# A change to a kernel

A Trainium2 kernel in raw Bass. Each change is traced through the code before it is run; then its result is given, and at the end why.

## The inputs

From the reference program:

~~~python
kernel_name = 'mk_lm_tower_d2_tok_ids512_r4_0eac89'
~~~

The reference program's inputs, by name, type and shape:

~~~text
x: int32 [8, 1024]
L0_tok_bin_embeddings: float32 [51, 128]
L0_tok_w1: float32 [1, 128]
L0_tok_b1: float32 [128]
L0_tok_w2: float32 [128, 128]
L0_tok_b2: float32 [128]
L0_attn_ln1_g: float32 [128]
L0_attn_ln1_b: float32 [128]
L0_attn_ln2_g: float32 [128]
L0_attn_ln2_b: float32 [128]
L0_attn_time_decay: float32 [128]
L0_attn_tm_q: float32 [1, 1, 128]
L0_attn_tm_k: float32 [1, 1, 128]
L0_attn_tm_v: float32 [1, 1, 128]
L0_attn_tm_g: float32 [1, 1, 128]
L0_attn_Wq: float32 [128, 128]
L0_attn_Wk: float32 [128, 128]
L0_attn_Wv: float32 [128, 128]
L0_attn_Wg: float32 [128, 128]
L0_attn_Wo: float32 [128, 128]
L0_attn_rms_scale: float32 [128]
L0_attn_W1: float32 [512, 128]
L0_attn_W2: float32 [128, 512]
L0_ffn_Wr: float32 [128, 8]
L0_ffn_W1: float32 [8, 128, 512]
L0_ffn_b1: float32 [8, 512]
L0_ffn_W2: float32 [8, 512, 128]
L0_ffn_b2: float32 [8, 128]
L1_attn_Lambda_re: float32 [128, 64]
L1_attn_Lambda_im: float32 [128, 64]
L1_attn_P: float32 [128, 64, 2]
L1_attn_B: float32 [128, 64, 2]
L1_attn_C: float32 [128, 64, 2]
L1_attn_D: float32 [128]
L1_attn_log_step: float32 [128]
L1_ffn_gate_w: float32 [4, 128]
L1_ffn_thr_w: float32 [1, 128]
L1_ffn_fc1_w: float32 [4, 128, 128]
L1_ffn_lora_A: float32 [4, 128, 16]
L1_ffn_lora_B: float32 [4, 16, 128]
L1_ffn_fc2_w: float32 [4, 128, 128]
~~~

## The kernel

This version passes the check below. Parts that the changes do not touch are left out, as marked.

~~~python
import numpy as np
import concourse.bass as bass
from concourse import mybir
from contextlib import ExitStack
F32 = mybir.dt.float32
I32 = mybir.dt.int32
U32 = mybir.dt.uint32
ALU = mybir.AluOpType
ACT = mybir.ActivationFunctionType
AX = mybir.AxisListType
P = 128
BATCH, SEQ, D = 8, 1024, 128
TILES = SEQ // P
NT = BATCH * TILES
TOK = BATCH * SEQ
HALF = 512
BINS = 51
class Steps:
    def __init__(self, eng, sem, i=0, per=0):
        self.eng, self.sem, self.base, self.per, self.n = eng, sem, i * per, per, 0
    def link(self, ins):
        ins.then_inc(self.sem, 1)
        self.n += 1
        self.eng.wait_ge(self.sem, self.base + self.n)
# ... lines 25 to 28 left out
    def __init__(self, nc, ctx, tag, banks=None):
        self.nc, self.ctx, self.tag, self.banks, self.used, self.sems = nc, ctx, tag, banks, 0, []
        ctx.callback(USED.extend, self.sems)
    def sb(self, name, shape, dt=F32):
        return self.ctx.enter_context(self.nc.sbuf_tensor(f"{self.tag}_{name}", shape, dt))
    def ps(self, shape=(P, HALF)):
        bank = self.banks[:, self.used, 0:int(np.prod(shape[1:]))]
# ... lines 36 to 39 left out
    def sem(self, name):
        self.sems.append(self.nc.alloc_semaphore(f"{self.tag}_{name}"))
        return self.sems[-1]
# ... lines 43 to 63 left out
def guess_root(nc, act, dst, var, s_out, s_act, n):
    nc.scalar.activation(dst[:, :], var[:, :], ACT.Ln).then_inc(s_act, 1)
    act.wait_ge(s_act, n + 1)
    nc.scalar.activation(dst[:, :], dst[:, :], ACT.Exp, scale=-0.5).then_inc(s_out, 1)
def refine_root(nc, st, r, var, tmp):
    TT = nc.vector.tensor_tensor
# ... lines 70 to 81 left out
def row_stats(nc, k, stats, mean, rstd, tag):
    with ExitStack() as ctx:
        m = Mem(nc, ctx, tag, k["banks"])
        var, sq = m.sb("var", [P, NT]), m.sb("sq", [P, NT])
        s_dve, s_var, s_guess, s_act = m.sem("dve"), m.sem("var"), m.sem("guess"), m.sem("act")
        with nc.Block() as block:
            @block.vector
            def _(dve):
                st = Steps(dve, s_dve)
                merge_stats(nc, st, stats[:, :, :], mean[:, :], sq[:, :], var[:, :]).then_inc(s_var, 1)
# ... lines 92 to 98 left out
def load_constants(nc, w, k):
    with ExitStack() as ctx:
        m = Mem(nc, ctx, "ld", k["banks"])
        s_in, s_ps, s_cp = m.sem("in"), m.sem("turned"), m.sem("copied")
# ... lines 103 to 119 left out
        with nc.Block() as block:
            @block.sync
            def _(sp):
                j = 0
                for src, n in loads:
                    sp.dma_start(raw[0:src.shape[0], j:j + n, :], src).then_inc(s_in, 16)
                    j += n
                sp.wait_ge(s_id, 4)
                sp.dma_start(k["bins"][0:BINS, 0:P], w["L0_tok_bin_embeddings"]).then_inc(s_in, 16)
                sp.dma_start(k["bins"][64:64 + BINS, P:2 * P], w["L0_tok_bin_embeddings"]).then_inc(s_in, 16)
                sp.wait_ge(s_in, 16 * (len(loads) + nvec + 2))
            @block.scalar
            def _(act):
                for j, n in enumerate(vectors):
                    nc.scalar.dma_start(raw[j:j + 1, len(jobs), :], w[n].rearrange("(a c) -> a c", a=1)).then_inc(s_in, 16)
                for j, n in enumerate(tms):
                    nc.scalar.dma_start(raw[len(vectors) + j:len(vectors) + j + 1, len(jobs), :],
                                        w[n].rearrange("a b c -> (a b) c")).then_inc(s_in, 16)
# ... lines 138 to 149 left out
            def _(pe):
                pe.wait_ge(s_id, 5)
                pe.wait_ge(s_in, 16 * (len(loads) + nvec + 2))
# ... lines 153 to 157 left out
            def _(dve):
                for j, (n, dst) in enumerate(every):
                    dve.wait_ge(s_ps, j + 1)
                    nc.vector.tensor_copy(dst, rows[j % 2][:, 0:n]).then_inc(s_cp, 1)
def embed_tokens(nc, w, k, H, stats):
    with ExitStack() as ctx:
# ... lines 164 to 181 left out
        inv = [m.sb(f"inv{u}", [P, 4]) for u in range(2)]
# ... lines 183 to 186 left out
        s_in, s_f, s_w, s_wc = m.sem("in"), m.sem("float"), m.sem("weights"), m.sem("wcopied")
# ... lines 188 to 190 left out
        s_dve, s_dve2 = m.sem("dve"), m.sem("dve2")
        NG = TOK // HALF
        with nc.Block() as block:
            @block.sync
            def _(sp):
                sp.dma_start(til_i[:, :], w["x"].rearrange("b (t c) -> (b t) c", c=P)).then_inc(s_in, 16)
                sp.dma_start(w1[:, :], w["L0_tok_w1"].rearrange("a c -> c a")).then_inc(s_in, 16)
                sp.dma_start(w2[:, :], w["L0_tok_w2"]).then_inc(s_in, 16)
                sp.dma_start(b2[:, :], w["L0_tok_b2"].rearrange("(c a) -> c a", a=1)).then_inc(s_in, 16)
                x = w["x"].rearrange("b (t c) -> (b t) c", t=1).rearrange("(a b) c -> a (b c)", a=1)
                for c in range(4):
                    part = slice(TOK // 4 * c, TOK // 4 * c + TOK // 4)
                    sp.dma_start(tok[:, part], x[:, part].broadcast_to([P, TOK // 4])).then_inc(s_tok[c], 16)
            @block.tensor
            def _(pe):
                pe.wait_ge(s_f, 1)
# ... lines 207 to 242 left out
            def _(act):
# ... lines 244 to 249 left out
                def keep_turned(g, u):
                    act.wait_ge(s_pT, g + 1)
                    nc.scalar.copy(pT[u][:, :], pp[u][:, 0:2 * P]).then_inc(s_pTc, 1)
                def keep(g, u):
                    act.wait_ge(s_emb, g + 1)
                    nc.scalar.copy(H[:, bass.ds(g * 4, 4), :], pe_[u][:, :].rearrange("p (s d) -> p s d", s=4)).then_inc(s_out, 1)
                act.wait_ge(s_in, 64)
# ... lines 257 to 273 left out
            def _(dve):
# ... lines 275 to 277 left out
                dve.wait_ge(s_in, 64)
                nc.vector.tensor_copy(til_f[:, :], til_i[:, :]).then_inc(s_f, 1)
# ... lines 280 to 287 left out
                def shift(g, u):
# ... lines 289 to 293 left out
                    nc.vector.tensor_tensor(ex[u][:, :, 1:BINS], ex[u][:, :, 1:BINS], spread(mx[u][:, :], BINS - 1),
                                            ALU.subtract).then_inc(s_sub, 1)
# ... lines 296 to 321 left out
    k["banks"] = m.ctx.enter_context(nc.psum_tensor("banks", [P, 8, HALF], F32))
# ... lines 323 to 333 left out
NL = len(LEVELS)
NEAR = LEVELS[-1]
UNIT = 2 * P
# ... lines 337 to 347 left out
def double_stats(nc, k, stats, mean, rstd, rstd2):
    with ExitStack() as ctx:
        m = Mem(nc, ctx, "dst", k["banks"])
        var, sq, var2 = (m.sb(n, [P, NT]) for n in ("var", "sq", "var2"))
        s_dve, s_var, s_out = m.sem("dve"), m.sem("var"), m.sem("guess")
        s_act = m.sem("act")
        TT, TS = nc.vector.tensor_tensor, nc.vector.tensor_scalar
# ... lines 355 to 379 left out
def attention(nc, w, k, H, X2, mean, rstd, stats):
    with ExitStack() as ctx:
# ... lines 382 to 400 left out
        kc, qc = m.sb("kc", [P, NL, SEQ // 2]), m.sb("qc", [P, NL, SEQ // 2])
# ... lines 402 to 412 left out
        PS = k["banks"]
# ... lines 414 to 423 left out
        with nc.Block() as block:
            @block.sync
            def _(sp):
                for dst, src in ((see, "c_see"), (heads, "c_heads"), (pick, "c_pick"), (up, "c_up"), (down, "c_down")):
                    sp.dma_start(dst[:, :], w[src]).then_inc(S["in"], 16)
                sp.wait_ge(S["in"], 80)
            @block.gpsimd
            def _(pool):
                TT = nc.gpsimd.tensor_tensor
                def mix(b, first):
                    pool.wait_ge(S["hs"], 2 * b + 2)
                    TT(diff, hs[:, 1:SEQ + 1], hs[:, 0:SEQ], ALU.subtract).then_inc(S["diff"], 1)
                    pool.wait_ge(S["ssv"], b + 1)
                    TT(root[:, :], ssv[:, :], half[:, :], ALU.pow).then_inc(S["root"], 1)
                def operands(b, first):
# ... lines 439 to 447 left out
                    ins.then_inc(S["kc"], 1)
# ... lines 449 to 458 left out
            def _(act):
# ... lines 460 to 476 left out
                def operands(b, first):
                    act.wait_ge(S["v"], b + 1)
                    nc.scalar.copy(flat(v), two_banks(2)).then_inc(S["vsb"], 1)
                    act.wait_ge(S["vT"], b + 1)
                    nc.scalar.copy(vT[:, :], two_banks(6)).then_inc(S["vTsb"], 1)
# ... lines 482 to 487 left out
                    for n, (name, b0, lo, hi) in enumerate((("vc01", 2, 0, 2), ("vc23", 6, 2, 4), ("vc4", 0, 4, 5))):
                        act.wait_ge(S[name], b + 1)
                        nc.scalar.copy(vc[:, lo:hi, :, :].rearrange("p a b c -> p (a b c)"), two_banks(b0, HALF * (hi - lo))).then_inc(S["vcsb"], 1)
                    act.wait_ge(S["kt"], b + 1)
                    nc.scalar.copy(flat(kendT), two_banks(2, P * (TILES - 1))).then_inc(S["ktsb"], 1)
# ... lines 493 to 504 left out
            def _(pe):
# ... lines 506 to 601 left out
                def values(k_):
                    g, (lo, hi) = k_ // 2, STEP[k_ % 2]
                    dst = PS[:, 4 + g // 2, UNIT * (g % 2):UNIT * (g % 2) + UNIT]
# ... lines 605 to 611 left out
                def core(b, first, last):
                    pe.wait_ge(S["kc"], b + 1)
# ... lines 614 to 656 left out
            def _(dve):
                TT, TS, STT = nc.vector.tensor_tensor, nc.vector.tensor_scalar, nc.vector.scalar_tensor_tensor
                def mix_part(st, b, k_):
                    if k_ == 0:
                        for t in range(TILES):
                            n = b * TILES + t
                            TS(X2[:, n, :], H[:, n, :], mean[:, bass.ds(n, 1)], rstd[:, bass.ds(n, 1)], ALU.subtract, ALU.mult)
                            ins = TS(xn[:, t, :], H[:, n, :], mean[:, bass.ds(n, 1)], rstd2[:, bass.ds(n, 1)], ALU.subtract, ALU.mult)
# ... lines 665 to 750 left out
                def add_out(b):
# ... lines 752 to 756 left out
                    for t in range(TILES):
                        nc.vector.bn_stats(stats[:, b * TILES + t, :], X2[:, b * TILES + t, :])
# ... lines 759 to 782 left out
def mlp(nc, w, k, H, X2, mean, rstd, stats, acc):
    with ExitStack() as ctx:
# ... lines 785 to 789 left out
        pf = [m.ps() for f in range(4)]
        po = [m.ps((P, 4, P)) for u in range(2)]
        s_xn, s_turned, s_h, s_up, s_gelu, s_down, s_out = (m.sem(n) for n in ("xn", "turned", "h", "up", "gelu", "down", "out"))
        s_dve = m.sem("dve")
        s_acc = [m.sem(f"acc{u}") for u in range(2)]
        reset_used(nc)
        G = NT // 4
        acc_v = acc.rearrange("(n p) c -> p n c", p=P)
        with nc.Block() as block:
            @block.sync
            def _(sp):
                for g, u, first, last, lead in pairs(sp, G):
                    sp.wait_ge(s_out, g + 1)
                    sp.dma_start(acc_v[:, bass.ds(g * 4, 4), :], H[:, bass.ds(g * 4, 4), :]).then_inc(s_acc[u], 16)
# ... lines 804 to 806 left out
            def _(dve):
                def normalise(g, u):
                    after(dve, s_turned, g - 1)
                    for t in range(4):
                        n = g * 4 + t
                        ins = nc.vector.tensor_scalar(xn[u][:, t, :], X2[:, n, :], mean[:, bass.ds(n, 1)], rstd[:, bass.ds(n, 1)],
                                                      ALU.subtract, ALU.mult)
                    ins.then_inc(s_xn, 1)
                def add(g, u):
                    st = Steps(dve, s_dve, g, 1)
                    c = bass.ds(g * 4, 4)
                    st.link(nc.vector.tensor_tensor(H[:, c, :], H[:, c, :], X2[:, c, :], ALU.add))
                    dve.wait_ge(s_down, g + 1)
                    nc.vector.tensor_tensor(H[:, c, :], H[:, c, :], po[u][:, :, :], ALU.add).then_inc(s_out, 1)
                    dve.wait_ge(s_out, g + 1)
                    for t in range(4):
                        nc.vector.bn_stats(stats[:, g * 4 + t, :], H[:, g * 4 + t, :])
                    st.close()
                normalise(0, 0)
                for g, u, first, last, lead in pairs(dve, G):
                    if not last:
                        normalise(g + 1, 1 - u)
# ... lines 829 to 832 left out
            def _(act):
# ... lines 834 to 837 left out
                for g, u, first, last, lead in pairs(act, G):
                    for f in range(4):
                        act.wait_ge(s_up, 4 * g + f + 1)
                        nc.scalar.activation(hid[u][:, f, :], pf[f][:, :], ACT.Gelu).then_inc(s_gelu, 1)
# ... lines 842 to 844 left out
            def _(pe):
# ... lines 846 to 851 left out
                def up(g, u):
                    pe.wait_ge(s_h, g + 1)
                    for f in range(4):
                        after(pe, s_gelu, 4 * g + f - 3)
                        nc.tensor.matmul(pf[f][:, :], k["W1T"][:, P * f:P * f + P], hT[u][:, :], start=True, stop=True).then_inc(s_up, 1)
# ... lines 857 to 879 left out
def moe_route(nc, w, k, H, mean, rstd, rows, lists, load_next):
    with ExitStack() as ctx:
        m = Mem(nc, ctx, "rt", k["banks"])
        Wr = m.sb("Wr", [P, EXPERTS])
        before, ids, iota = m.sb("before", [P, P]), m.sb("ids", [P, 2 * NT]), m.sb("iota", [P, P])
# ... lines 885 to 887 left out
        EN = lambda n, dt=F32: m.sb(n, [P, EXPERTS, NT], dt)
        lg, below, mask, eq, pref, tot = EN("lg"), EN("below"), EN("mask"), EN("eq"), EN("pref"), EN("tot")
        expo, prob = EN("expo"), m.sb("prob", [P, NT, EXPERTS])
        part, blk = EN("part"), EN("blk")
# ... lines 892 to 905 left out
        pa, pb, pc, pd = m.ps(), m.ps(), m.ps(), m.ps()
# ... lines 907 to 911 left out
        s_in, s_pe, s_dve, s_act, s_dve2, s_cnt, s_mask, s_dve3 = (m.sem(n) for n in (
            "in", "pe", "dve", "act", "dve2", "cnt", "mask", "dve3"))
# ... lines 914 to 918 left out
        with nc.Block() as block:
            @block.sync
            def _(sp):
                for dst, src in ((Wr, "L0_ffn_Wr"), (before, "c_before"), (ids, "c_ids"), (iota, "c_iota")):
                    sp.dma_start(dst[:, :], w[src]).then_inc(s_in, 16)
# ... lines 924 to 929 left out
                sp.wait_ge(s_in, 64)
            @block.vector
            def _(dve):
                def normalise(g, u):
                    after(dve, s_turned, g - 1)
                    after(dve, s_row[u], 8 * (g - u))
                    for t in range(4):
                        n = g * 4 + t
                        ins = nc.vector.tensor_scalar(xn[u][:, t, :], H[:, n, :], mean[:, bass.ds(n, 1)], rstd[:, bass.ds(n, 1)],
                                                      ALU.subtract, ALU.mult)
                    ins.then_inc(s_xn, 1)
                dve.wait_ge(s_in, 64)
# ... lines 942 to 944 left out
                normalise(0, 0)
                for g, u, first, last, lead in pairs(dve, G):
                    if not last:
                        normalise(g + 1, 1 - u)
# ... lines 949 to 951 left out
            def _(act):
                for g, u, first, last, lead in pairs(act, G):
                    act.wait_ge(s_turned, g + 1)
                    nc.scalar.copy(xT[u][:, :], pt[u][:, :]).then_inc(s_xT, 1)
# ... lines 956 to 974 left out
        with nc.Block() as block:
            @block.tensor
            def _(pe):
                pe.wait_ge(s_dve, 1)
                nc.tensor.transpose(pa[0:EXPERTS, 0:P], mx[:, :], k["ident"][:, :]).then_inc(s_pe, 1)
                pe.wait_ge(s_dve, 3)
                nc.tensor.matmul(pb[:, 0:EXPERTS], k["ones"][0:EXPERTS, :], dg[:, :], start=True, stop=True).then_inc(s_pe, 1)
                pe.wait_ge(s_dve, 5)
# ... lines 983 to 986 left out
                pe.wait_ge(s_dve2, 1)
                nc.tensor.matmul(pa[:, 0:EXPERTS], k["ones"][:, :], cnt[:, :], start=True, stop=True)
                nc.tensor.matmul(pc[:, :], before[:, :], flat(eq), start=True, stop=True)
                nc.tensor.matmul(pd[:, :], k["ones"][:, :], flat(eq), start=True, stop=True).then_inc(s_pe, 1)
                pe.wait_ge(s_dve2, 2)
# ... lines 992 to 994 left out
            def _(act):
                act.wait_ge(s_dve, 4)
                nc.scalar.activation(flat(expo), flat(below), ACT.Exp, scale=-1.0).then_inc(s_act, 1)
            @block.vector
            def _(dve):
                st = Steps(dve, s_dve)
# ... lines 1001 to 1007 left out
                st.link(nc.vector.tensor_tensor(below[:, :, :], spread(mx[:, :], NT), lg[:, :, :], ALU.subtract))
# ... lines 1009 to 1033 left out
                nc.vector.tensor_reduce(cnt[:, :], mask[:, :, :], AX.X, ALU.add).then_inc(s_dve2, 1)
                dve.wait_ge(s_pe, 4)
                nc.vector.tensor_scalar(need[:, :], pa[:, 0:EXPERTS], -1.0, float(CAP), ALU.mult, ALU.add)
                def ahead(within, whole):
# ... lines 1038 to 1041 left out
                    st.link(nc.vector.tensor_tensor(flat(pref), flat(pref), flat(tot), ALU.subtract))
                    st.link(nc.vector.tensor_tensor(flat(pref), flat(pref), within, ALU.add))
                ahead(pc[:, :], pd[:, :])
                st.link(nc.vector.tensor_tensor(pref[:, :, :], pref[:, :, :], spread(need[:, :], NT), ALU.is_lt))
                st.link(nc.vector.tensor_tensor(eq[:, :, :], eq[:, :, :], pref[:, :, :], ALU.mult))
                nc.vector.tensor_tensor(mask[:, :, :], mask[:, :, :], eq[:, :, :], ALU.add).then_inc(s_dve2, 1)
# ... lines 1048 to 1053 left out
                nc.vector.tensor_copy(flat(part), flat(parti))
                st.link(nc.vector.tensor_copy(flat(blk), flat(blki)))
            @block.sync
            def _(sp):
                sp.wait_ge(s_dve, 7)
                sp.dma_start(rows_v[:, :, P:ROW], prob[:, :, :]).then_inc(s_in, 16)
                sp.wait_ge(s_in, 80)
                sp.wait_ge(s_next, 16 * 13)
        with nc.Block() as block:
# ... lines 1063 to 1092 left out
            def _(act):
                for e, u, first, last, lead in pairs(act, EXPERTS):
                    for c in range(CH):
                        after(act, s_onep, CH * e + c - 1)
                        nc.scalar.copy(wide[c % 2][:, :, :], spread(part[:, e, bass.ds(8 * c, 8)], P)).then_inc(s_wide, 1)
# ... lines 1098 to 1107 left out
def moe_experts(nc, w, k, rows, acc, lists):
    with ExitStack() as ctx:
# ... lines 1110 to 1122 left out
        pf = [m.ps() for f in range(4)]
# ... lines 1124 to 1144 left out
        with nc.Block() as block:
# ... lines 1146 to 1156 left out
            def _(pool):
# ... lines 1158 to 1161 left out
                for e in range(-3, EXPERTS):
# ... lines 1163 to 1172 left out
                    for c in range(NBLK):
                        nc.gpsimd.indirect_dma_start(acc, bass.IndirectOffsetOnAxis(ap=lists[:, e, c:c + 1], axis=0), y[e % 2][:, c, :], None,
# ... lines 1175 to 1197 left out
            def _(act):
                def keep_turned(e, u):
                    for h in range(2):
                        act.wait_ge(s_turned, 2 * e + h + 1)
                        nc.scalar.copy(selT[h][:, :], pt[h][:, :]).then_inc(s_selT, 1)
                keep_turned(0, 0)
                for e, u, first, last, lead in pairs(act, EXPERTS):
                    act.wait_ge(s_wt, e + 1)
                    for h in range(2):
                        for f in range(4):
                            act.wait_ge(s_up, 8 * e + 4 * h + f + 1)
                            nc.scalar.activation(hid[h][:, f, :], pf[f][:, :], ACT.Gelu, bias=bs[u][:, f:f + 1]).then_inc(s_gelu, 1)
# ... lines 1210 to 1212 left out
            def _(pe):
# ... lines 1214 to 1220 left out
                def up(e, u):
                    pe.wait_ge(s_w[u], (e - u) * 24 + 48)
                    for h in range(2):
                        pe.wait_ge(s_selT, 2 * e + h + 1)
                        for f in range(4):
                            after(pe, s_gelu, 8 * e + 4 * h + f - 3)
                            nc.tensor.matmul(pf[f][:, :], W1[u][:, P * f:P * f + P], selT[h][:, :], start=True, stop=True).then_inc(s_up, 1)
# ... lines 1228 to 1244 left out
def ffn(nc, w, k, H, mean, rstd, out):
    with ExitStack() as ctx:
# ... lines 1247 to 1265 left out
        pf = [m.ps() for e in range(2)]
        po = [m.ps((P, 4, D)) for u in range(2)]
        s_in, s_t, s_tc, s_dve = m.sem("in"), m.sem("t"), m.sem("tc"), m.sem("dve")
        (s_xn, s_turned, s_xT, s_fc1, s_hid, s_low, s_lowc, s_gate, s_gatec, s_exp, s_weight, s_wide, s_wT, s_wl, s_o, s_y, s_dve2) = (m.sem(n) for n in (
            "xn", "turned", "xT", "fc1", "hid", "low", "lowc", "gate", "gatec", "exp", "weight", "wide", "wT", "wl", "o", "y", "dve2"))
# ... lines 1271 to 1273 left out
        with nc.Block() as block:
            @block.sync
            def _(sp):
                for e in range(FEXP):
                    sp.dma_start(raw[:, e, :], w["L1_ffn_fc2_w"][e]).then_inc(s_in, 16)
                sp.dma_start(raw[0:FEXP * LORA, 4, :], w["L1_ffn_lora_B"].rearrange("e r o -> (e r) o")).then_inc(s_in, 16)
                sp.dma_start(raw[0:FEXP, 5, :], w["L1_ffn_gate_w"]).then_inc(s_in, 16)
                sp.dma_start(raw[FEXP:FEXP + 1, 5, :], w["L1_ffn_thr_w"]).then_inc(s_in, 16)
                sp.dma_start(Ar[:, :, :], w["L1_ffn_lora_A"].rearrange("e h r -> h e r")).then_inc(s_in, 16)
                sp.wait_ge(s_in, 128)
            @block.tensor
            def _(pe):
                pe.wait_ge(s_in, 128)
# ... lines 1287 to 1296 left out
            def _(dve):
# ... lines 1298 to 1301 left out
                dve.wait_ge(s_in, 128)
# ... lines 1303 to 1308 left out
        with nc.Block() as block:
            @block.vector
            def _(dve):
                def normalise(g, u):
                    after(dve, s_turned, g - 1)
                    for t in range(4):
                        n = g * 4 + t
                        ins = nc.vector.tensor_scalar(xn[u][:, t, :], H[:, n, :], mean[:, bass.ds(n, 1)], rstd[:, bass.ds(n, 1)],
                                                      ALU.subtract, ALU.mult)
                    ins.then_inc(s_xn, 1)
                def logits(g, u):
                    st = Steps(dve, s_dve, g, 1)
                    dve.wait_ge(s_gate, g + 1)
                    st.link(nc.vector.tensor_reduce(t4[u][:, :], pg[:, :, 0:FEXP], AX.X, ALU.max))
                    nc.vector.tensor_tensor(lg[u][:, :, 0:FEXP], pg[:, :, 0:FEXP], spread(t4[u][:, :], FEXP), ALU.subtract)
                    nc.vector.tensor_copy(lg[u][:, :, FEXP:FEXP + 1], pg[:, :, FEXP:FEXP + 1]).then_inc(s_gatec, 1)
                    st.close()
                def weigh(g, u):
                    st = Steps(dve, s_dve2, g, 8)
# ... lines 1328 to 1334 left out
                    st.link(TT(e_, e_, spread(g_, FEXP), ALU.subtract))
# ... lines 1336 to 1345 left out
                def add(g, u):
                    dve.wait_ge(s_o, g + 1)
                    after(dve, s_store[u], 8 * (g - u))
                    nc.vector.tensor_tensor(yo[u][:, :, :], H[:, bass.ds(g * 4, 4), :], po[u][:, :, :], ALU.add).then_inc(s_y, 1)
                normalise(0, 0)
                for g, u, first, last, lead in pairs(dve, G):
                    if not first:
                        logits(g - 1, 1 - u)
                    if not last:
                        normalise(g + 1, 1 - u)
# ... lines 1356 to 1373 left out
            def _(act):
                def keep_turned(g, u):
                    act.wait_ge(s_turned, g + 1)
                    nc.scalar.copy(xT[u][:, :], pt[:, :]).then_inc(s_xT, 1)
                def relu(g, u, experts):
                    for e in experts:
                        act.wait_ge(s_fc1, FEXP * g + e + 1)
                        nc.scalar.activation(hid[u][:, e, :], pf[e % 2][:, :], ACT.Relu).then_inc(s_hid, 1)
# ... lines 1382 to 1386 left out
                def keep_low(g, u):
                    act.wait_ge(s_low, g + 1)
                    after(act, s_o, g - 1)
                    nc.scalar.copy(low[u][:, :], pl[:, :]).then_inc(s_lowc, 1)
# ... lines 1391 to 1403 left out
            def _(pe):
# ... lines 1405 to 1410 left out
                def hidden(g, u):
                    pe.wait_ge(s_xT, g + 1)
                    for e in range(FEXP):
                        after(pe, s_hid, FEXP * g + e - 1)
                        nc.tensor.matmul(pf[e % 2][:, :], k["fc1T"][:, e, :], xT[u][:, :], start=True, stop=True).then_inc(s_fc1, 1)
# ... lines 1416 to 1460 left out
NF = 8
COMPLEX = range(2, NF)
# ... lines 1463 to 1470 left out
def ssm_tables():
# ... lines 1472 to 1481 left out
    fwd, inv = [], []
    F = freqs()
    for c in range(NF):
        for wt_ in range(2):
# ... lines 1486 to 1493 left out
            fwd += mats
# ... lines 1495 to 1498 left out
            inv += [IC, IS] + ([-IS] if c in COMPLEX else [])
    f32 = lambda a: np.ascontiguousarray(a, dtype=np.float32)
    return {"c_tau2": f32(np.tile((tau.reshape(-1) ** 2), (P, 1))), "c_tau": f32(tau_cols), "c_halves": f32(halves),
            "c_kcos": f32((np.cos(ang) * wt).transpose(1, 0, 2)), "c_ksin": f32((-np.sin(ang) * wt).transpose(1, 0, 2)),
            "c_alt": f32(((-1.0) ** np.arange(P))[None] / SEQ),
            "c_fwd": f32(np.array(fwd).transpose(1, 0, 2)), "c_inv": f32(np.array(inv).transpose(1, 0, 2))}
def matrix_at():
    at, n = {}, 0
    for c in range(NF):
        for h in range(2):
# ... lines 1509 to 1514 stand in the diff
            "rs": m.sb("rs", [2, 64]), "Drow": m.sb("Drow", [1, P]),
            "tau2": m.sb("tau2", [P, HALF]), "tau": m.sb("tau", [P, 12]), "halves": m.sb("halves", [P, 4]), "alt": m.sb("alt", [1, P]),
            "kcos": m.sb("kcos", [P, LQ, SEQ // 2]), "ksin": m.sb("ksin", [P, LQ, SEQ // 2])}
def load_ssm_inputs(sp, w, b, sem):
# ... lines 1519 to 1522 left out
    sp.dma_start(b["rs"][:, :], w["L1_attn_log_step"].rearrange("(a p) -> a p", a=2)).then_inc(sem, 16)
    sp.dma_start(b["Drow"][:, :], w["L1_attn_D"].rearrange("(a p) -> a p", a=1)).then_inc(sem, 16)
    for n in ("tau2", "tau", "halves", "alt"):
# ... lines 1526 to 1532 stand in the diff
        NA = 9
        rsT, sb_ = m.sb("rsT", [64, 2]), m.sb("sbc", [64, 2, 64])
# ... lines 1535 to 1543 left out
        late = [m.sb(f"late{j}", [P, 4, HALF]) for j in range(3)]
        sqr, guess, R = ([t[:, u, :] for u in range(4)] for t in late)
        A, B = ([W2[:, 32 * j + 16 * u:32 * j + 16 * u + 16, :, :].rearrange("p n a s -> p (n a s)").rearrange("p (h s) -> p h s", s=8)
                 for u in range(2)] for j in range(2))
        KP = [late[u][:, :, :].rearrange("p (a b) (c d) -> p a b c d", a=2, c=4) for u in range(2)]
# ... lines 1549 to 1555 stand in the diff
        two = lambda n: [m.sem(f"{n}{u}") for u in range(2)]
        s_guess, s_R = [m.sem(f"guess{u}") for u in range(2)], [m.sem(f"R{u}") for u in range(4)]
        s_S, s_Sc, s_act2, s_dve5 = two("S"), two("Sc"), m.sem("act2"), m.sem("dve5")
        flat = lambda t: t[:, :, :].rearrange("p a b -> p (a b)")
# ... lines 1560 to 1573 stand in the diff
                pe.wait_ge(s_dve, 2)
                I64 = k["ident"][0:64, 0:64]
                nc.tensor.transpose(pa[:, 64:128], sb_[:, :, :].rearrange("p a b -> p (a b)"), I64)
# ... lines 1577 to 1582 left out
                pe.wait_ge(s_dve, PRODUCTS_READY)
# ... lines 1584 to 1596 left out
                for t in range(4):
                    c = slice(P * t, P * t + P)
                    for q in range(LQ):
                        dst = (pc, pd)[q // 2][:, c]
                        nc.tensor.matmul(dst, kcos[:, q, c], PQ[:, q, 0, :], start=(q % 2 == 0), stop=False, skip_group_check=True)
                        ins = nc.tensor.matmul(dst, ksin[:, q, c], PQ[:, q, 1, :], start=False, stop=(q == 3), skip_group_check=True)
                        if q == 1:
                            nc.tensor.matmul(dst, alt[:, :], p512[:, :], start=False, stop=True, skip_group_check=True)
                ins.then_inc(s_pe, 1)
            @block.scalar
            def _(act):
                act.wait_ge(s_dve, 1)
                nc.scalar.activation(rsT[:, :], rsT[:, :], ACT.Exp).then_inc(s_act, 1)
                nc.scalar.preload_act_table_set("natural_log_exp_and_others")
                act.wait_ge(s_dve, SQUARE_READY)
# ... lines 1612 to 1627 left out
            def _(dve):
                st = Steps(dve, s_dve)
# ... lines 1630 to 1644 left out
                TT(mr[:, :], t1[:, 0, 0, :], t1[:, 0, 1, :], ALU.subtract)
# ... lines 1646 to 1657 left out
                st.link(TT(ci, t1[:, :, 1, :], t2[:, :, 1, :], ALU.subtract))
                st.link(TT(WW[:, 2], WW[:, 2], over(ns), MUL))
                assert st.n == PRODUCTS_READY
                def times(out, x, yr, yi, conj):
                    TT(t1[:, :, :, :], WW[:, x], over(yr), MUL)
                    st.link(TT(t2[:, :, :, :], WW[:, x], over(yi), MUL))
                    TT(WW[:, out, :, 0, :], t1[:, :, 0, :], t2[:, :, 1, :], ALU.add if conj else ALU.subtract)
                    st.link(TT(WW[:, out, :, 1, :], t1[:, :, 1, :], t2[:, :, 0, :], ALU.subtract if conj else ALU.add))
# ... lines 1666 to 1678 left out
                def reciprocals(i):
                    s5 = Steps(dve, s_dve5, i, 2)
                    for v in range(2):
# ... lines 1682 to 1687 left out
                        for n in range(TILES_EACH // 2):
                            n = i * TILES_EACH + v * (TILES_EACH // 2) + n
                            nc.vector.bn_stats(stats[:, n, :], H[:, n, :])
# ... lines 1691 to 1712 left out
                for v in range(LQ // 2):
# ... lines 1714 to 1735 left out
                    TT(a0, a0, a1, ALU.subtract)
# ... lines 1737 to 1744 left out
                    st.link(TT(a6, a6, a7, ALU.subtract))
                    TT(a1, a1, a5, MUL)
                    st.link(TT(a6, a6, a5, MUL))
                    for u in range(2):
                        TT(a1[:, u], kr[4 * u], a1[:, u], ALU.subtract)
                    for u in range(2):
                        ins = TT(a6[:, u], ki[4 * u], a6[:, u], ALU.subtract)
                    st.link(ins)
                    TT(a0[:, :, 0], a1[:, :, 0], a1[:, :, 1], ALU.add)
                    st.link(TT(a0[:, :, 1], a6[:, :, 0], a6[:, :, 1], ALU.subtract))
# ... lines 1755 to 1757 left out
                        STT(out=out(0), in0=unpair(a0[:, u, 1, :]), scalar=NT_(q), in1=unpair(a0[:, u, 0, :]), op0=MUL, op1=ALU.add)
                        ins = STT(out=out(1), in0=unpair(a0[:, u, 0, :]), scalar=T(q), in1=unpair(a0[:, u, 1, :]), op0=MUL, op1=ALU.add)
                    if v < LQ // 2 - 1:
# ... lines 1761 to 1775 stand in the diff
        names = "s02 d02 s13 d13 f0 f4 r1 n1 r3 n3".split()
        Y = {n: m.sb(n, [P, 2 * W_]) for n in names}
        KA, KB = m.sb("KA", [P, NF, 2, P]), m.sb("KB", [P, NF, P])
        dc = m.sb("dc", [P, 1])
        T1 = [m.sb(f"T1{u}", [P, 2, NB, P]) for u in range(2)]
        T2 = [m.sb(f"T2{u}", [P, 2, NB, P]) for u in range(2)]
        YF = m.sb("YF", [P, NF, 2, W_])
        Z = [m.sb(f"Z{j}", [P, 2 * W_]) for j in range(8)]
        F = [m.sb(f"F{j}", [P, 2 * W_]) for j in range(6)]
# ... lines 1785 to 1791 stand in the diff
        inputs = {0: ("f0", None), 1: ("f4", None), 2: ("r1", "n1"), 3: ("r1", "n1"), 4: ("d02", "d13"), 5: ("d02", "d13"),
                  6: ("r3", "n3"), 7: ("r3", "n3")}
        results = [((0,), 0), ((1,), 0), ((2, 3), 0), ((2, 3), 1), ((4, 5), 0), ((4, 5), 1), ((6, 7), 0), ((6, 7), 1)]
        def split(x, nb, st):
            y = {n: Y[n][:, 0:2 * nb * P] for n in names}
# ... lines 1797 to 1806 left out
        def forward(c, dst, nb):
            a, b = inputs[c]
            terms = [(0, a), (1, b)] if b else [(0, a)]
            for part in range(2):
# ... lines 1811 to 1834 stand in the diff
                        if j >= 4:
                            pe.wait_ge(s_zc, 8 * i + j - 3)
                        elif not isinstance(i, int):
                            pe.wait_ge(s_zc, 8 * (i - 1) + j + 5)
                        for h in range(2):
                            n = 0
                            for c in cs_:
                                for src, mat in (((0, 0), (1, 1)), ((0, 2), (1, 0)))[kind]:
                                    ins = nc.tensor.matmul(pz[j % 4][:, W_ * h:W_ * h + W_], inv[:, at[c, h] + mat, :], YF[:, c, src, :],
# ... lines 1844 to 1846 left out
                def spectrum(i):
                    pe.wait_ge(s_y, i + 1)
                    for c in range(NF):
                        if c >= 4:
                            pe.wait_ge(s_used, NF * i + c - 3)
                        elif not isinstance(i, int):
                            pe.wait_ge(s_used, NF * (i - 1) + c + 5)
                        forward(c, lambda p_: pf[c % 4][:, W_ * p_:W_ * p_ + W_], NB).then_inc(s_tile, 1)
                spectrum(0)
                pe.wait_ge(s_inv, 16)
                for i in passes(pe, BATCH // NB - 1):
                    back(i)
                    spectrum(i + 1)
# ... lines 1860 to 1865 stand in the diff
                    for j in range(8):
                        act.wait_ge(s_z, 8 * i + j + 1)
                        nc.scalar.copy(Z[j][:, :], pz[j % 4][:, :]).then_inc(s_zc, 1)
            @block.gpsimd
            def _(pool):
                for i in passes(pool, BATCH // NB):
                    for c in range(NF):
                        pool.wait_ge(s_used, NF * i + c + 1)
                        u = c % 2
                        o = lambda p_: YF[:, c, p_, :].rearrange("p (b h) -> p b h", b=NB)
# ... lines 1876 to 1878 left out
            def _(dve):
                def inputs_of(i, again=True):
                    s2 = Steps(dve, s_dve2, i, 1)
                    if again:
                        normalise(i)
                    dve.wait_ge(s_xu, i + 1)
                    split(lambda j: xu[:, j].rearrange("p w b h -> p (w b h)"), NB, s2).then_inc(s_y, 1)
                    s2.close()
                def normalise(i):
                    for b in range(NB):
                        for t in range(TILES):
# ... lines 1890 to 1913 stand in the diff
                        dve.wait_ge(s_prod, NF * i + c - 1)
                    elif not isinstance(i, int):
                        dve.wait_ge(s_prod, NF * (i - 1) + c + 7)
                    u = c % 2
                    src = pf[c % 4][:, :].rearrange("p (c b h) -> p c b h", c=2, b=NB)
                    TT(T1[u][:, :, :, :], src, KA[:, c, :, :].unsqueeze(2).broadcast_to([P, 2, NB, P]), MUL)
                    TT(T2[u][:, :, :, :], src, KB[:, c, :].unsqueeze(1).unsqueeze(1).broadcast_to([P, 2, NB, P]), MUL).then_inc(s_used, 1)
                def outputs(i, part, s3):
                    z0, z4, r1, i1, r2, i2, r3, i3 = (z[:, :] for z in Z)
                    sA, dA, sr, dr, si, di = (F[n][:, :] for n in range(6))
                    if part == 0:
# ... lines 1925 to 1928 left out
                    if part == 1:
# ... lines 1930 to 1932 left out
                    if part == 2:
# ... lines 1934 to 1936 left out
                    if part == 3:
# ... lines 1938 to 1940 left out
                    if part == 4:
                        TT(z0, z0, sr, ADD)
                        TT(z4, z4, di, SUB)
                    if part == 5:
                        STT(out=r1, in0=r3, scalar=C8, in1=r1, op0=MUL, op1=ADD)
                        s3.link(STT(out=i1, in0=i3, scalar=-C8, in1=i1, op0=MUL, op1=ADD))
                    if part in (6, 7):
                        for j in (0, 1) if part == 6 else (2, 3):
                            y = (z0, r1, z4, i1)[j]
                            for b in range(NB):
                                dst = H[:, bass.ds((i * NB + b) * TILES + 2 * j, 2), :]
                                ins = TT(dst, dst, y.rearrange("p (w b h) -> p w b h", w=2, b=NB)[:, :, b, :], ADD)
                        if part == 7:
                            s3.link(ins)
# ... lines 1955 to 1961 stand in the diff
                    s3 = Steps(dve, s_dve3, i, 4)
                    inputs_of(i + 1)
                    for c in range(NF):
# ... lines 1965 to 1968 left out
                for c in range(NF):
# ... lines 1970 to 1972 left out
def tower(nc, w, out):
    USED.clear()
    rows = nc.dram_tensor("rows", (TOK, ROW), F32).ap()
    acc = nc.dram_tensor("acc", (TOK, D), F32).ap()
    with ExitStack() as ctx:
        m = Mem(nc, ctx, "all")
        k = constants(nc, m)
        H = m.sb("H", [P, NT, D])
        mean, rstd = m.sb("mean", [P, NT]), m.sb("rstd", [P, NT])
        stats = m.sb("stats", [P, NT, 6])
        load_constants(nc, w, k)
        embed_tokens(nc, w, k, H, stats)
        with ExitStack() as ctx2:
            X2 = Mem(nc, ctx2, "x2").sb("X2", [P, NT, D])
            attention(nc, w, k, H, X2, mean, rstd, stats)
            row_stats(nc, k, stats, mean, rstd, "st_mlp")
# ... lines 1989 to 2003 stand in the diff
    import numpy as _np
    import concourse.bacc as _bacc
    from concourse import mybir as _mybir
# ... lines 2007 to 2017 left out
~~~

## The check

Each version is built for the chip and then run in the instruction-level simulator with its race detector on. The run must end, and the outputs must be finite and agree with the reference within bounds. A version can fail by a data race, a semaphore race, a deadlock, NaN or inf, wrong values, a read of memory that it has not written, or a refusal by the build. The simulator fills memory that was never written with NaN and refuses most reads of bytes that still belong to an earlier tile.

## Change 1, to the kernel above

~~~diff
--- before.py
+++ after.py
@@ -1509,6 +1509,7 @@
             at[c, h] = n
             n += 3 if c in COMPLEX else 2
     return at, n
+EARLY = matrix_at()[0][4, 0]
 def ssm_inputs(m):
     return {"rl": m.sb("rl", [64, 2, P]),
             "r3": m.sb("r3", [64, 3, 2 * P]),
@@ -1526,7 +1527,7 @@
         sp.dma_start(b[n][:, :], w["c_" + n]).then_inc(sem, 16)
     for n in ("kcos", "ksin"):
         sp.dma_start(b[n][:, :, :], w["c_" + n]).then_inc(sem, 16)
-def ssm_kernel(nc, w, k, Kt, b, H, acc, stats):
+def ssm_kernel(nc, w, k, Kt, b, H, acc, stats, fwd_early):
     rl, r3, rs, Drow, tau2, tau, halves, alt, kcos, ksin = (b[n] for n in "rl r3 rs Drow tau2 tau halves alt kcos ksin".split())
     with ExitStack() as ctx:
         m = Mem(nc, ctx, "sk", k["banks"])
@@ -1549,7 +1550,7 @@
         tmp = ([late[2][:, j, :].rearrange("p (u a b) -> p u a b", u=2, a=2) for j in range(4)]
                + [WW[:, j].rearrange("p v c n -> p (v c n)").rearrange("p (u a b) -> p u a b", u=2, a=2) for j in range(4)])
         PQ = m.sb("PQ", [P, LQ, 2, P])
-        odd = m.sb("odd", [P, 4 * P])
+        odd = late[0][:, 0, :]
         pa, pb, pc, pd = m.ps(), m.ps(), m.ps(), m.ps()
         ps = [m.ps((P, LQ, 64)) for u in range(2)]
         s_pe, s_dve, s_act, s_k = m.sem("pe"), m.sem("dve"), m.sem("act"), m.sem("k")
@@ -1560,14 +1561,17 @@
         CHUNKS = 4
         per = NT // CHUNKS
         s_H = [m.sem(f"H{c}") for c in range(CHUNKS)]
+        s_early = m.sem("early")
         acc_v = acc.rearrange("(n p) c -> p n c", p=P)
         with nc.Block() as block:
             @block.sync
             def _(sp):
                 for c in range(CHUNKS):
                     sp.dma_start(H[:, per * c:per * c + per, :], acc_v[:, per * c:per * c + per, :]).then_inc(s_H[c], 16)
+                sp.dma_start(fwd_early[:, :, :], w["c_fwd"][:, 0:EARLY, :]).then_inc(s_early, 16)
                 for c in range(CHUNKS):
                     sp.wait_ge(s_H[c], 16)
+                sp.wait_ge(s_early, 16)
             @block.tensor
             def _(pe):
                 nc.tensor.transpose(pa[0:64, 0:2], rs[:, :], k["ident"][0:2, 0:2]).then_inc(s_pe, 1)
@@ -1761,15 +1765,16 @@
                         st.link(ins)
                 ins.then_inc(s_k, 1)
                 dve.wait_ge(s_pe, 4)
-                st.link(nc.vector.tensor_copy(odd[:, :], pd[:, :]))
-                TT(Kt[:, 0:4, :].rearrange("p a b -> p (a b)"), pc[:, :], odd[:, :], ALU.add)
-                st.link(TT(Kt[:, 4:8, :].rearrange("p a b -> p (a b)"), pc[:, :], odd[:, :], ALU.subtract))
+                st.link(nc.vector.tensor_copy(odd, pd[:, :]))
+                TT(Kt[:, 0:4, :].rearrange("p a b -> p (a b)"), pc[:, :], odd, ALU.add)
+                st.link(TT(Kt[:, 4:8, :].rearrange("p a b -> p (a b)"), pc[:, :], odd, ALU.subtract))
                 st.link(TT(Kt[0:1, 0, :], Kt[0:1, 0, :], Drow[:, :], ALU.add))
-def ssm_convolve(nc, w, k, H, mean, rstd, Kt, stats):
+def ssm_convolve(nc, w, k, H, mean, rstd, Kt, stats, fwd_early):
     with ExitStack() as ctx:
         m = Mem(nc, ctx, "sc", k["banks"])
         at, NM = matrix_at()
-        fwd, inv = m.sb("fwd", [P, NM, P]), m.sb("inv", [P, NM, P])
+        fwd_late, inv = m.sb("fwd_late", [P, NM - EARLY, P]), m.sb("inv", [P, NM, P])
+        fwd = lambda n: fwd_early[:, n, :] if n < EARLY else fwd_late[:, n - EARLY, :]
         NB = 2
         W_ = NB * P
         xu = m.sb("xu", [P, 4, 2, NB, P])
@@ -1785,7 +1790,7 @@
         pf = [m.ps() for j in range(4)]
         pz = [m.ps() for j in range(4)]
         s_inv, s_xu = m.sem("inv"), m.sem("xu")
-        s_in, s_f, s_kf, s_dve, s_dve2, s_kc = m.sem("in"), m.sem("f"), m.sem("kf"), m.sem("dve"), m.sem("dve2"), m.sem("kc")
+        s_in, s_f, s_kf, s_dve, s_dve2, s_ka = m.sem("in"), m.sem("f"), m.sem("kf"), m.sem("dve"), m.sem("dve2"), m.sem("ka")
         s_y, s_tile, s_used, s_z, s_zc, s_h, s_prod, s_dve3 = (m.sem(n) for n in ("y", "tile", "used", "z", "zc", "h", "prod", "dve3"))
         TT, MUL, ADD, SUB = nc.vector.tensor_tensor, ALU.mult, ALU.add, ALU.subtract
         STT = nc.vector.scalar_tensor_tensor
@@ -1811,24 +1816,26 @@
                 n = 0
                 for h in range(2):
                     for j, name in terms:
-                        ins = nc.tensor.matmul(dst(part), fwd[:, at[c, h] + part + j, :], Y[name][:, h * nb * P:(h + 1) * nb * P],
+                        ins = nc.tensor.matmul(dst(part), fwd(at[c, h] + part + j), Y[name][:, h * nb * P:(h + 1) * nb * P],
                                                start=(n == 0), stop=(n == 2 * len(terms) - 1), skip_group_check=True)
                         n += 1
             return ins
+        def spectrum_part(c, part):
+            return pz[2 * part + c // 4][:, P * (c % 4):P * (c % 4) + P]
         with nc.Block() as block:
             @block.sync
             def _(sp):
-                sp.dma_start(fwd[:, :, :], w["c_fwd"]).then_inc(s_in, 16)
+                sp.dma_start(fwd_late[:, :, :], w["c_fwd"][:, EARLY:NM, :]).then_inc(s_in, 16)
                 sp.dma_start(inv[:, :, :], w["c_inv"]).then_inc(s_inv, 16)
                 sp.wait_ge(s_inv, 16)
             @block.tensor
             def _(pe):
-                pe.wait_ge(s_in, 16)
                 pe.wait_ge(s_kf, 1)
                 for c in range(NF):
-                    ins = forward(c, lambda p_: pf[c // 2][:, P * (2 * (c % 2) + p_):P * (2 * (c % 2) + p_) + P], 1)
+                    if c == 4:
+                        pe.wait_ge(s_in, 16)
+                    ins = forward(c, lambda p_: spectrum_part(c, p_), 1)
                 ins.then_inc(s_f, 1)
-                pe.wait_ge(s_kc, 1)
                 def back(i):
                     pe.wait_ge(s_prod, NF * i + NF)
                     for j, (cs_, kind) in enumerate(results):
@@ -1860,6 +1867,11 @@
                 back(BATCH // NB - 1)
             @block.scalar
             def _(act):
+                act.wait_ge(s_f, 1)
+                for c in range(NF):
+                    for j in range(2 if c else 1):
+                        ins = nc.scalar.copy(KA[:, c, j, :], spectrum_part(c, 0))
+                ins.then_inc(s_ka, 1)
                 for i in passes(act, BATCH // NB):
                     if not isinstance(i, int):
                         act.wait_ge(s_h, i)
@@ -1890,24 +1902,19 @@
                             n = (i * NB + b) * TILES + t
                             ins = nc.vector.tensor_scalar(xu[:, t // 2, t % 2, b, :], H[:, n, :], mean[:, bass.ds(n, 1)], rstd[:, bass.ds(n, 1)], SUB, MUL)
                     ins.then_inc(s_xu, 1)
-                normalise(0)
                 st = Steps(dve, s_dve)
                 st.link(nc.vector.memset(dc[:, :], 1.0))
                 st.link(nc.vector.memset(dc[0:1, :], 0.0))
                 split(lambda j: Kt[:, 2 * j:2 * j + 2, :].rearrange("p a b -> p (a b)"), 1, st).then_inc(s_kf, 1)
+                normalise(0)
                 dve.wait_ge(s_f, 1)
-                for c in range(NF):
-                    src = lambda p_: pf[c // 2][:, P * (2 * (c % 2) + p_):P * (2 * (c % 2) + p_) + P]
-                    nc.vector.tensor_copy(KA[:, c, 0, :], src(0))
-                    if c:
-                        nc.vector.tensor_copy(KA[:, c, 1, :], src(0))
-                        ins = nc.vector.tensor_copy(KB[:, c, :], src(1))
-                    else:
-                        ins = nc.vector.tensor_scalar(KB[:, c, :], src(1), dc[:, 0:1], None, MUL)
-                st.link(ins)
+                inputs_of(0, again=False)
+                nc.vector.tensor_scalar(KB[:, 0, :], spectrum_part(0, 1), dc[:, 0:1], None, MUL)
+                for c in range(1, NF):
+                    nc.vector.tensor_copy(KB[:, c, :], spectrum_part(c, 1))
+                dve.wait_ge(s_ka, 1)
                 st.link(nc.vector.tensor_scalar(KA[:, 0, 1, :], KA[:, 0, 0, :], dc[:, 0:1], None, MUL))
-                nc.vector.tensor_copy(KA[0:1, 0, 1, :], pf[0][0:1, P:2 * P]).then_inc(s_kc, 1)
-                dve.wait_ge(s_kc, 1)
+                st.link(nc.vector.tensor_copy(KA[0:1, 0, 1, :], spectrum_part(0, 1)[0:1, :]))
                 def products(i, c):
                     dve.wait_ge(s_tile, NF * i + c + 1)
                     if c >= 2:
@@ -1955,7 +1962,6 @@
                             for n in range(NB * TILES):
                                 ins = nc.vector.bn_stats(stats[:, i * (NB * TILES) + n, :], H[:, i * (NB * TILES) + n, :])
                             ins.then_inc(s_h, 1)
-                inputs_of(0, again=False)
                 for c in range(NF):
                     products(0, c)
                 for i in passes(dve, BATCH // NB - 1):
@@ -1989,15 +1995,16 @@
             mlp(nc, w, k, H, X2, mean, rstd, stats, acc)
         row_stats(nc, k, stats, mean, rstd, "st_moe")
         Kt = m.sb("Kt", [P, TILES, P])
+        fwd_early = m.sb("fwd_early", [P, EARLY, P])
         with ExitStack() as ctx2:
             ssm = ssm_inputs(Mem(nc, ctx2, "si"))
             with ExitStack() as ctx3:
                 lists = Mem(nc, ctx3, "moe").sb("lists", [P, EXPERTS, NBLK], U32)
                 moe_route(nc, w, k, H, mean, rstd, rows, lists, lambda sp, sem: load_ssm_inputs(sp, w, ssm, sem))
                 moe_experts(nc, w, k, rows, acc, lists)
-            ssm_kernel(nc, w, k, Kt, ssm, H, acc, stats)
+            ssm_kernel(nc, w, k, Kt, ssm, H, acc, stats, fwd_early)
         row_stats(nc, k, stats, mean, rstd, "st_ssm")
-        ssm_convolve(nc, w, k, H, mean, rstd, Kt, stats)
+        ssm_convolve(nc, w, k, H, mean, rstd, Kt, stats, fwd_early)
         row_stats(nc, k, stats, mean, rstd, "st_ffn")
         ffn(nc, w, k, H, mean, rstd, out)
 def kernel(**inputs):
~~~

### Trace

1. The hunks, in order.
- `EARLY = matrix_at()[0][4, 0]`: a module constant.
- `ssm_kernel` takes `fwd_early`; `odd` becomes `late[0][:, 0, :]` instead of its own [P, 512] buffer.
- New semaphore `s_early`; one DMA on sync of `c_fwd[:, 0:EARLY, :]` into `fwd_early`, with a wait.
- The three uses of `odd` change form.
- `ssm_convolve`: `fwd` becomes a function over `fwd_early` and `fwd_late`.
- `s_kc` gives way to `s_ka`.
- The kernel spectrum moves from `pf` to `pz` through `spectrum_part`; `s_in` now covers only `fwd_late`, waited at `c == 4`; the wait on `s_kc` is gone.
- Scalar copies `KA`; vector copies `KB`.
- `normalise(0)` and `inputs_of(0, again=False)` move.
- `tower` allocates `fwd_early` and passes it.

2. EARLY. `n += 3 if c in COMPLEX else 2`, with two values of h for each c. c = 0 and 1 use 2·2·2 = 8 slots, c = 2 and 3 use 2·2·3 = 12. So `at[4, 0]` = 20, and NM = 8 + 6·6 = 44. `matrix_at`, `NF` and `COMPLEX` stand above the new line. The largest early index is `at[3, 1] + 1 + 1` = 17 + 2 = 19, inside [0, 20). For c = 4 the first is 20, which maps to late 0. The last is 41 + 2 = 43, which maps to late 23 of 24. No matrix straddles the split.

3. Who fills `fwd_early` before PE reads it? The sync queue issues the DMA with `then_inc(s_early, 16)` and ends on `sp.wait_ge(s_early, 16)`. The Trainium skill's page on DMA bandwidth and descriptors says that only the full 16 means all data landed, and `s_early` has just this one DMA. The block cannot end before that wait; `row_stats` and the convolve block follow. The shapes are [P, 20, P] on both sides. `fwd_early` is held by the outer `m`, so nothing frees it in between. The bytes are complete before use.

4. `odd` over `late[0]`. `late[0]` also carries `sqr` and `KP[0]`. Can a reader still be active at `tensor_copy(odd, pd[:, :])`? That copy follows `dve.wait_ge(s_pe, 4)`, and PE's matmuls behind that increment read `kcos`, `ksin`, `PQ`, `alt` and `p512`. The vector code that builds `PQ` comes earlier on the same engine, and its last instruction carries `ins.then_inc(s_k, 1)`. The scalar users of `sqr` belong to the stage that feeds these values, though their waits are in omitted lines. After the copy nothing printed reads `KP`. The copy is linked, so both TT reads see it complete. Each TT has one PSUM operand (`pc`) and one SBUF operand, and `late[0][:, 0, :]` is [P, 512], like `pd`. The printed lines show no live value lost.

5. Accumulation in the new banks. `spectrum_part(c, part)` gives `pz[2 * part + c // 4]`, columns 128·(c % 4). c = 0 part 0: `pz[0]` columns 0 to 127. c = 3 part 1: `pz[2]` columns 384 to 511. c = 7 part 1: `pz[3]` columns 384 to 511. Four groups share each bank. Does a later `start` damage an earlier group? `forward` finishes all of one part's matmuls before the next part, so no two groups are open in one bank. The skill's PSUM page states that `first_mm` clears bits and not data, so finished columns survive.

6. `s_in`. It now counts a single DMA, `fwd_late`, and reaches 16. PE waits at c = 4, the first c that touches `fwd_late`; c = 0 to 3 read only `fwd_early`. Later `spectrum(i)` calls come after that wait in PE order. `inv` retains its `s_inv` wait.

7. The removed `pe.wait_ge(s_kc, 1)`. It kept `spectrum(0)` from overwriting `pf` while vector still read it. Now `spectrum(0)` writes `pf[0..3]`, which hold nothing from the kernel spectrum. The exposed banks are `pz`, written by `back(0)`. Its first line is `pe.wait_ge(s_prod, NF * i + NF)`, 8 for i = 0. `s_prod` follows the pool work, which waits for `s_used` up to 8; `s_used` is raised in `products(0, c)`. Those stand behind `dve.wait_ge(s_ka, 1)` and two links. `s_ka` is on scalar's last copy, and the final link is on vector's last read of `pz[2]`. So every reader is done before `back(0)`.

8. Bank conflicts among readers. After `s_f` scalar reads part 0: `pz[0]` and `pz[1]`. Vector reads part 1: `pz[2]` and `pz[3]`, including `spectrum_part(0, 1)[0:1, :]`. PE writes `pf` meanwhile. `pf` and `pz` come from eight successive `m.ps()` calls, one bank each. No bank is touched by two engines together.

9. KA and KB contents. Scalar writes `KA[:, 0, 0, :]` for c = 0 and both halves for c = 1 to 7, which is 15 copies. Vector writes `KB[:, 0, :]` with `dc`, KB 1 to 7 by copy, then `KA[:, 0, 1, :]` from `KA[:, 0, 0, :]` after the `s_ka` wait. Its row 0 is then overwritten from part 1 of c = 0, the same quantity as the old `pf[0][0:1, P:2 * P]`. The two KA writes are separated by `st.link`. The KB writes carry no increment, but the later linked instructions on the same in-order engine cover them before `products(0, 0)`. `dc` was linked after both memsets. All elements are defined.

10. Reordering of `inputs_of(0, again=False)`. It rewrites `Y`, which PE read in `forward`. The preceding `dve.wait_ge(s_f, 1)` stands on PE's last of those matmuls, so that is closed. It waits `s_xu` ≥ 1, raised by `normalise(0)` just before, and its Steps on `s_dve2` have base 0, while the open `st` uses `s_dve`. Both functions are defined above their calls. `s_y` reaches 1 earlier than before, and PE looks for it only in `spectrum(0)`, after its own `forward` matmuls.

11. Cycles? Vector raises `s_kf` without waiting on PE; PE raises `s_f` after `s_kf` and `s_in`; scalar raises `s_ka` after `s_f`; vector then goes on. PE's `spectrum(0)` does c = 0 to 3, and c = 4 waits `s_used` ≥ 1, which vector gives once past `s_ka`. Scalar's later loop waits on `s_z`, after its copies. Nothing loops back.

12. Space. `fwd_early` is 20·512 = 10240 bytes per partition, live from the MoE stage to `ffn`; `odd` gives back 2048 in `ssm_kernel`. In `ssm_convolve`, 10240 + 24·512 = 22528 bytes equals the old `fwd`. The MoE, `ssm_kernel` and `ffn` totals cannot be formed, since many allocations are omitted. This remains the main uncertainty, along with one extra semaphore.

13. Weighing. No fault was found. The riskiest new access is `back(0)` writing `pz` where scalar and vector read the kernel spectrum, and `pe.wait_ge(s_prod, NF * i + NF)`, reached only through `s_ka`, closes it. The early matrices are closed by the wait on `s_early`. The forecast is a pass, with a small reserve for space in the stages whose totals are hidden.

Verdict before the run: it passes the check (chance of passing: 88 in 100).

### Result

The version passed the check.

## Why change 1 passed

A near version failed with a data race:

~~~text
PsumBankConflict: PSUM bank conflict (core 0): DVE READ(banks) and the earlier Activation READ(banks) both use PSUM bank 4, partitions 0-31, and nothing orders them: the earlier instruction is Activation instruction #717 and engine DVE is only synchronized with Activation instructions through #714.
Prior Instruction I-8119 : ACT TensorCopy out=[dt.float32@sc_KA_set+384:[[2048, 128], [1, 128]]] in=[dt.float32@banks_set+2304:[[4096, 128], [1, 128]]] 
[cut]
~~~

From that version to this one:

~~~diff
--- before.py
+++ after.py
@@ -1822,5 +1822,5 @@
             return ins
         def spectrum_part(c, part):
-            return pz[c // 2][:, P * (2 * (c % 2) + part):P * (2 * (c % 2) + part) + P]
+            return pz[2 * part + c // 4][:, P * (c % 4):P * (c % 4) + P]
         with nc.Block() as block:
             @block.sync
~~~

The easiest place to break is the new sharing of the kernel spectrum. After `s_f`, the scalar engine copies part 0 into `KA` while the vector engine reads part 1 into `KB`. Nothing orders the two until `dve.wait_ge(s_ka, 1)`, which comes after the `KB` reads.

The deciding rule is that two engines may not access one PSUM bank in the same partitions unordered, even when both only read. The message states it, and the Trainium skill's PSUM page lists ScalarE-read with VectorE-read as a collision.

`return pz[2 * part + c // 4][:, P * (c % 4):P * (c % 4) + P]` keeps the readers apart: part 0 lies in `pz[0]` and `pz[1]`, part 1 in `pz[2]` and `pz[3]`. The near version used `pz[c // 2]`, with both parts of two values of c in one bank.

Its message fits exactly. Input offset 2304 is 4·512 + 256, bank 4 column 256, which is c = 1 part 0. Output offset 384 in `KA` is c = 1, j = 1. The DVE read of bank 4 is likely a part 1 read of c = 0 or 1.

In the kernel before the change only the vector engine read the spectrum. PE's reuse of `pz` in `back(0)` waits on `s_prod`, reached only after `s_ka` and the last vector read.

On a chip. No chip run of this version is shown, and a pass in the simulator leaves that open.

The trace in hindsight. The forecast was right. Step 8 decided it: it sets scalar on `pz[0]` and `pz[1]` and vector on `pz[2]` and `pz[3]`, the very separation whose lack the near version's run reports. Step 13 names `back(0)` as the riskiest access instead; that one is really closed by `s_prod`. The counts hold: EARLY 20, NM 44, 15 scalar copies, 10240 + 12288 = 22528 bytes. Step 4 rested partly on left-out waits for the scalar users of `sqr`, step 7 on the left-out pool line that raises `s_prod`, and step 12 on hidden allocations. The pass settles the space and semaphore doubts for the build, and shows that the simulator found no race on `late[0]`.

To carry over. When PSUM evacuation is split between the scalar and vector engines with no wait between them, compute the bank of every slice each engine reads and check that the two sets are disjoint, since unordered reads of one bank in the same partitions conflict too.
